# A change to a kernel

A Trainium2 kernel in raw Bass. Each change is traced through the code before it is run; then its result is given, and at the end why.

## The inputs

From the reference program:

~~~python
kernel_name = 'mk_adj_preln_d1_adj_r2_b7f4cd'
_drawn_inputs = setup_inputs
def setup_inputs(seed: int=0):
    np.random.seed(seed)
    _w = jnp.asarray
    def _rec_inputs():
        import jax
        import jax.numpy as jnp
        _gk = jax.random.key(seed)
        x = -0.0005207 + 1.001 * jax.random.normal(jax.random.fold_in(_gk, 1), (4096, 128), jnp.float32)
        _a = jax.random.bernoulli(jax.random.fold_in(_gk, 2), 0.00195312, (4096, 4096))
        _a = jnp.logical_or(_a, jnp.swapaxes(_a, -1, -2))
        _a = jnp.logical_or(_a, jnp.eye(4096, dtype=bool))
        _af = _a.astype(jnp.float32)
        adj = _af
        return (x, adj)
    x, adj = _rec_inputs()
    def _L0_gnn_setup():
        import jax, jax.numpy as jnp
        import numpy as np
        N = 4096
        EMB = 128
        EDGE_P = 0.004
        LN_EPS = 1e-05
        def _layernorm(h, g, b):
            mu = jnp.mean(h, axis=-1, keepdims=True)
            var = jnp.mean(jnp.square(h - mu), axis=-1, keepdims=True)
            return (h - mu) * jax.lax.rsqrt(var + LN_EPS) * g + b
        key = jax.random.key(seed)
        ks = jax.random.split(key, 10)
        x = jax.random.normal(ks[0], (N, EMB), dtype=jnp.float32)
        adj = (jax.random.uniform(ks[1], (N, N)) < EDGE_P).astype(jnp.float32)
        adj = jnp.fill_diagonal(adj, 1.0, inplace=False)
        s = 1.0 / np.sqrt(EMB)
        W1 = jax.random.normal(ks[2], (EMB, EMB), dtype=jnp.float32) * s
        b1 = jax.random.normal(ks[3], (EMB,), dtype=jnp.float32) * s
        W2 = jax.random.normal(ks[4], (EMB, EMB), dtype=jnp.float32) * s
        b2 = jax.random.normal(ks[5], (EMB,), dtype=jnp.float32) * s
        W3 = jax.random.normal(ks[6], (EMB, EMB), dtype=jnp.float32) * s
        b3 = jax.random.normal(ks[7], (EMB,), dtype=jnp.float32) * s
        ones = jnp.ones((EMB,), jnp.float32)
        zeros = jnp.zeros((EMB,), jnp.float32)
        return {'x': x, 'adj': adj, 'W1': W1, 'b1': b1, 'W2': W2, 'b2': b2, 'W3': W3, 'b3': b3, 'g1': ones, 'be1': zeros, 'g2': ones, 'be2': zeros, 'g3': ones, 'be3': zeros}
    _L0_gnn_all = _L0_gnn_setup()
    _L0_gnn_in = {k: v for k, v in _L0_gnn_all.items() if k in ('W1', 'b1', 'W2', 'b2', 'W3', 'b3', 'g1', 'be1', 'g2', 'be2', 'g3', 'be3')}
    del _L0_gnn_all
    return {'x': x, 'adj': adj, 'L0_gnn_W1': _L0_gnn_in['W1'], 'L0_gnn_b1': _L0_gnn_in['b1'], 'L0_gnn_W2': _L0_gnn_in['W2'], 'L0_gnn_b2': _L0_gnn_in['b2'], 'L0_gnn_W3': _L0_gnn_in['W3'], 'L0_gnn_b3': _L0_gnn_in['b3'], 'L0_gnn_g1': _L0_gnn_in['g1'], 'L0_gnn_be1': _L0_gnn_in['be1'], 'L0_gnn_g2': _L0_gnn_in['g2'], 'L0_gnn_be2': _L0_gnn_in['be2'], 'L0_gnn_g3': _L0_gnn_in['g3'], 'L0_gnn_be3': _L0_gnn_in['be3']}
def setup_inputs(seed=0):
    import zlib
    import numpy as np
    out = dict(_drawn_inputs(seed))
    spreads = {'L0_gnn_g1': (1.0, 0.2),
     'L0_gnn_be1': (0.0, 0.1),
     'L0_gnn_g2': (1.0, 0.2),
     'L0_gnn_be2': (0.0, 0.1),
     'L0_gnn_g3': (1.0, 0.2),
     'L0_gnn_be3': (0.0, 0.1)}
    factors = {}
    for name, (base, spread) in spreads.items():
        noise = np.random.default_rng([zlib.crc32(name.encode()), seed]).standard_normal(out[name].shape)
        drawn = base * np.exp(spread * noise) if base else spread * noise
        out[name] = jnp.asarray(drawn.astype(out[name].dtype))
    for name, factor in factors.items():
        out[name] = (out[name] * factor).astype(out[name].dtype)
    return out
~~~

## The kernel

This version passes the check below.

~~~python
from contextlib import ExitStack
import concourse.bass as bass
from concourse import mybir
FP32 = mybir.dt.float32
FP16 = mybir.dt.float16
FP8 = mybir.dt.float8e4
FP8W = mybir.dt.float8e5
I32 = mybir.dt.int32
ALU = mybir.AluOpType
ACT = mybir.ActivationFunctionType
AX = mybir.AxisListType
P = 128
N = 4096
E = 128
T = N // P
CW = 512
NC = N // CW
TC = CW // P
LAYERS = 3
EPS = 1e-5
HS_SCALE = 4096.0
UNIT = 2048
UPB = N // UNIT
UNITS = T * UPB
SLOTS = 4
NA = 6
PRO_BANK, SYM_BANK = 6, 7
XPARTS = 4
DIGITS = 8
GROUPS = []
_used = DIGITS + 1
for _k in range(T):
    _need = _k // TC + 1
    if _used + _need > DIGITS:
        GROUPS.append([])
        _used = 0
    GROUPS[-1].append((_k, _used))
    _used += _need
GROUP_ENDS = {g[-1][0]: n for n, g in enumerate(GROUPS)}
GROUP_STARTS = {g[0][0]: n for n, g in enumerate(GROUPS)}
FIRST_DIGIT = {k: d for g in GROUPS for k, d in g}
ITEMS = [(l, c, c * TC, TC) for l in range(LAYERS) for c in range(NC)]
_l, _c, _t, _n = ITEMS.pop()
ITEMS += [(_l, _c, _t, _n // 2), (_l, _c - 2, _t + _n // 2, _n // 2)]
LAST = 2 * NC
PACE, N_LAG, H_LAG = 12, 23, 26
WIDE = 4
FIRST_AT = [0] * NA + [(q - NA + 1) * T for q in range(NA, NC)]
FIRST_AT += [(NC - NA + max(WIDE, q - NC + 1)) * T for q in range(NC, LAST)]
FIRST_AT += [FIRST_AT[-1] + max(2, q - LAST + 1) * T for q in range(LAST, len(ITEMS))]
BACK_AT = []
for _q, _f in enumerate(FIRST_AT):
    BACK_AT.append(max(_f + 3, BACK_AT[-1] + (PACE if _q < LAST else 4) if BACK_AT else 0))
RUNS = [[0]]
for _q in range(1, LAST):
    if BACK_AT[_q] > BACK_AT[_q - 1] + H_LAG:
        RUNS.append([])
    RUNS[-1].append(_q)
EV_EXACT = 0
EV_SYM = EV_EXACT + UNITS
EV_LO = EV_SYM + len(GROUPS)
EV_END = EV_LO + LAYERS * T
_NORM = ["y", "stats", "moments", "variance", "rstd", "centred"]
_NEXT = ["n_transposed", "nT_copied", "projected", "h", "h_kept", "h_scaled", "hs_stored"]
_LAYER = ["row_transposed", "rowT_copied", "summed", "dinv_fetched", "residual_fetched", "scaled"]
STEPS = ([["dinv_fetched"] + _NORM + ["n"] + _NEXT]
         + [_LAYER + _NORM + ["gained", "n"] + _NEXT] * (LAYERS - 1)
         + [_LAYER + _NORM + ["gained", "n", "result"]])
def tile_begins(stage, i):
    return i * len(STEPS[stage]) + (1 + T * sum(len(STEPS[s]) for s in range(stage)))
def after(stage, i, step):
    return tile_begins(stage, i) + (STEPS[stage].index(step) + 1)
def general_sync(nc, sp, m):
    for stage in range(LAYERS + 1):
        with sp.Fori(0, T) as i:
            sp.wait_ge(m.step, tile_begins(stage, i))
            if stage:
                sp.dma_start(m.row[:, :], m.adj[bass.ts(i, P), :]).then_inc(m.row_in, 16)
            if stage in (0, LAYERS):
                sp.dma_start(m.xt[:, :], m.x[bass.ts(i, P), :]).then_inc(m.x_in, 16)
            if stage == LAYERS:
                sp.wait_ge(m.step, after(stage, i, "result"))
                sp.dma_start(m.out[bass.ts(i, P), :], m.result[:, :]).then_inc(m.stored, 16)
    sp.wait_ge(m.stored, 16 * T)
def general_tensor(nc, pe, m):
    for stage in range(LAYERS + 1):
        with pe.Fori(0, T) as i:
            if stage:
                pe.wait_ge(m.row_in, (i + (stage - 1) * T + 1) * 16)
                for k in range(T):
                    last = nc.tensor.transpose(m.bank[k // TC][:, (k % TC) * P:(k % TC + 1) * P],
                                               m.row[:, k * P:(k + 1) * P], m.ident[:, :])
                last.then_inc(m.step, 1)
                pe.wait_ge(m.step, after(stage, i, "rowT_copied"))
                for k in range(T):
                    last = nc.tensor.matmul(m.bank[0][:, 0:E], m.rowT[:, k, :], m.hs[(stage - 1) % 2][:, k, :],
                                            start=(k == 0), stop=(k == T - 1))
                last.then_inc(m.step, 1)
            if stage < LAYERS:
                pe.wait_ge(m.step, after(stage, i, "n"))
                nc.tensor.transpose(m.bank[1][:, 0:P], m.n[:, :], m.ident[:, :]).then_inc(m.step, 1)
                pe.wait_ge(m.step, after(stage, i, "nT_copied"))
                nc.tensor.matmul(m.bank[2][:, 0:E], m.nT[:, :], m.w[:, stage, :], start=True,
                                 stop=True).then_inc(m.step, 1)
def general_scalar(nc, act, m):
    for stage in range(LAYERS + 1):
        with act.Fori(0, T) as i:
            if stage:
                act.wait_ge(m.step, after(stage, i, "row_transposed"))
                for c in range(NC):
                    last = nc.scalar.activation(m.rowT[:, c * TC:(c + 1) * TC, :], m.tiles(m.bank[c][:, :]), ACT.Copy)
                last.then_inc(m.step, 1)
            if stage < LAYERS:
                act.wait_ge(m.step, after(stage, i, "n_transposed"))
                nc.scalar.activation(m.nT[:, :], m.bank[1][:, 0:P], ACT.Copy).then_inc(m.step, 1)
def general_pool(nc, pool, m):
    for stage in range(LAYERS + 1):
        with pool.Fori(0, T) as i:
            pool.wait_ge(m.step, after(stage, i, "moments"))
            nc.gpsimd.tensor_tensor(m.var[:, :], m.mv[:, 1:2], m.eps[:, :], ALU.add).then_inc(m.step, 1)
            pool.wait_ge(m.step, after(stage, i, "variance"))
            nc.gpsimd.tensor_tensor(m.rstd[:, :], m.var[:, :], m.mhalf[:, 0:1], ALU.pow).then_inc(m.step, 1)
def general_vector(nc, dve, m):
    def carry():
        nc.vector.memset(m.carrier[:, :], 0.0)
    nc.vector.memset(m.eps[:, :], EPS).then_inc(m.step, 1)
    for stage in range(LAYERS + 1):
        with dve.Fori(0, T) as i:
            def then(ins, step):
                ins.then_inc(m.step, 1)
                dve.wait_ge(m.step, after(stage, i, step))
            if stage:
                dve.wait_ge(m.step, after(stage, i, "summed"))
                carry()
                then(nc.vector.tensor_copy(m.dinv_i[:, :], m.dinv[:, bass.ds(i, 1)]), "dinv_fetched")
                carry()
                then(nc.vector.tensor_copy(m.res_i[:, :], m.res[:, bass.ds(i, 1), :]), "residual_fetched")
                then(nc.vector.tensor_scalar(m.y[:, :], m.bank[0][:, 0:E], m.dinv_i[:, :], 0.0, ALU.mult, ALU.max),
                     "scaled")
                then(nc.vector.tensor_tensor(m.y[:, :], m.y[:, :], m.res_i[:, :], ALU.add), "y")
            else:
                dve.wait_ge(m.x_in, (i + 1) * 16)
                dve.wait_ge(m.step, tile_begins(stage, i))
                carry()
                then(nc.vector.tensor_copy(m.dinv_i[:, :], m.dinv[:, bass.ds(i, 1)]), "dinv_fetched")
                then(nc.vector.tensor_copy(m.y[:, :], m.xt[:, :]), "y")
            then(nc.vector.bn_stats(m.st[:, :], m.y[:, :]), "stats")
            carry()
            then(nc.vector.bn_aggr(m.mv[:, :], m.st[:, :]), "moments")
            dve.wait_ge(m.step, after(stage, i, "rstd"))
            then(nc.vector.tensor_scalar(m.y[:, :], m.y[:, :], m.mv[:, 0:1], m.rstd[:, :], ALU.subtract, ALU.mult),
                 "centred")
            if stage:
                then(nc.vector.tensor_tensor(m.y[:, :], m.y[:, :], m.g[:, stage - 1, :], ALU.mult), "gained")
                then(nc.vector.tensor_tensor(m.n[:, :], m.y[:, :], m.be[:, stage - 1, :], ALU.add), "n")
            else:
                then(nc.vector.tensor_scalar(m.n[:, :], m.y[:, :], 0.0, None, ALU.max), "n")
            if stage < LAYERS:
                dve.wait_ge(m.step, after(stage, i, "projected"))
                then(nc.vector.tensor_tensor(m.h[:, :], m.bank[2][:, 0:E], m.b[:, stage, :], ALU.add), "h")
                kept = m.n if stage else m.h
                carry()
                then(nc.vector.tensor_copy(m.res[:, bass.ds(i, 1), :], kept[:, :]), "h_kept")
                then(nc.vector.tensor_scalar(m.h[:, :], m.h[:, :], m.dinv_i[:, :], None, ALU.mult), "h_scaled")
                carry()
                then(nc.vector.tensor_copy(m.hs[stage % 2][:, bass.ds(i, 1), :], m.h[:, :]), "hs_stored")
            else:
                dve.wait_ge(m.x_in, (i + T + 1) * 16)
                then(nc.vector.tensor_tensor(m.result[:, :], m.n[:, :], m.xt[:, :], ALU.add), "result")
def build(nc, x, adj, w, b, g, be, out):
    x_v = x.rearrange("(t p) e -> p t e", p=P)
    out_v = out.rearrange("(t p) e -> p t e", p=P)
    adj_v = adj.rearrange("(t p) n -> t p n", p=P)
    ctx = ExitStack()
    with ctx:
        def sb(name, shape, dt):
            return ctx.enter_context(nc.sbuf_tensor(name, shape, dt))
        def sem(name):
            return ctx.enter_context(nc.semaphore(name))
        adj8 = sb("adj8", [P, T, N], FP8)
        stage = sb("stage", [P, SLOTS * UNIT], FP32)
        nres = sb("nres", [P, T, E], FP32)
        hs_a = sb("hs_a", [P, T, 2, E], FP16)
        ident = sb("ident", [P, P], FP32)
        wplus = sb("wplus", [P, DIGITS, P], FP8W)
        wminus = sb("wminus", [P, DIGITS, P], FP8W)
        zeros = sb("zeros", [P, P], FP8W)
        w_sb = sb("w_sb", [P, LAYERS, E], FP32)
        b_bc = sb("b_bc", [P, LAYERS, E], FP32)
        g_bc = sb("g_bc", [P, LAYERS, E], FP32)
        be_bc = sb("be_bc", [P, LAYERS, E], FP32)
        junk = sb("junk", [P, 2, UNIT], FP8)
        evidence = sb("evidence", [P, EV_END], FP32)
        rs_part = sb("rs_part", [P, T, UPB], FP32)
        rowsum = sb("rowsum", [P, T], FP32)
        dinv = sb("dinv", [P, T], FP32)
        dinv_in = sb("dinv_in", [P, T], FP32)
        dinv_out = sb("dinv_out", [P, T], FP32)
        mhalf = sb("mhalf", [P, TC], FP32)
        ones = sb("ones", [P, 1], FP32)
        st0 = sb("st0", [P, TC, 6], FP32)
        mv0 = sb("mv0", [P, TC, 2], FP32)
        var0 = sb("var0", [P, TC], FP32)
        rstd0 = sb("rstd0", [P, T], FP32)
        st = sb("st", [P, TC, 6], FP32)
        mv = sb("mv", [P, 2, TC, 2], FP32)
        vare = sb("vare", [P, 2, TC], FP32)
        rstd = sb("rstd", [P, 2, TC], FP32)
        nmean = sb("nmean", [P, 2, TC], FP32)
        nmr = sb("nmr", [P, 2, TC], FP32)
        ev_sum = sb("ev_sum", [P, 1], FP32)
        clean = sb("clean", [1, 1], I32)
        x_sb = adj8[:, T - 4:T, :].rearrange("p a n -> p (a n)").bitcast(FP32).rearrange("p (t e) -> p t e", e=E)
        xT = adj8[:, T - 5:T - 4, :].rearrange("p a n -> p (a n)").bitcast(FP32).rearrange("p (s n) -> p s n", n=CW)
        hs_b = stage[:, 0:N].bitcast(FP16).rearrange("p (t h e) -> p t h e", h=2, e=E)
        xb = stage[:, 0:N].rearrange("p (t e) -> p t e", e=E)
        def epi(n):
            return stage[:, N + 2 * n * CW:N + 2 * (n + 1) * CW].rearrange("p (s n) -> p s n", n=CW)
        reluT, nT, yb, hb = epi(0), epi(1), epi(2), epi(3)
        hs_of = [hs_a, hs_b, hs_a]
        bank = [ctx.enter_context(nc.psum_tensor(f"bank{i}", [P, CW], FP32)) for i in range(NC)]
        def tiles(ap):
            return ap.rearrange("p (t e) -> p t e", e=E)
        x_in = [sem(f"x_in{i}") for i in range(XPARTS)]
        params_in = sem("params_in")
        x_again = sem("x_again")
        slot_in = [sem(f"slot_in{i}") for i in range(SLOTS)]
        ident_0 = sem("ident_0")
        ident_ok = sem("ident_ok")
        const_ok = sem("const_ok")
        converted = sem("converted")
        checked = sem("checked")
        pool_step = sem("pool_step")
        dinv_ok = sem("dinv_ok")
        dout_ok = sem("dout_ok")
        stat0 = sem("stat0")
        mv0_ok = sem("mv0_ok")
        rstd0_ok = sem("rstd0_ok")
        relu0_ok = sem("relu0_ok")
        xT_ps = sem("xT_ps")
        xT_ok = sem("xT_ok")
        h1_ps = sem("h1_ps")
        h1_ok = sem("h1_ok")
        hi1_ok = sem("hi1_ok")
        lo1_ok = sem("lo1_ok")
        sym_ps = sem("sym_ps")
        sym_read = sem("sym_read")
        acc_done = sem("acc_done")
        relu_ok = sem("relu_ok")
        back_ps = sem("back_ps")
        y_ok = sem("y_ok")
        stat_ok = sem("stat_ok")
        mv_ok = sem("mv_ok")
        rstd_ok = sem("rstd_ok")
        nmean_ok = sem("nmean_ok")
        z_ok = sem("z_ok")
        zg_ok = sem("zg_ok")
        n_ok = sem("n_ok")
        nT_ps = sem("nT_ps")
        nT_ok = sem("nT_ok")
        h_ps = sem("h_ps")
        h_ok = sem("h_ok")
        hi_ok = sem("hi_ok")
        lo_ok = sem("lo_ok")
        xb_ok = sem("xb_ok")
        ev_step = sem("ev_step")
        ev_ps = sem("ev_ps")
        clean_ok = sem("clean_ok")
        out_done = sem("out_done")
        class General:
            pass
        m = General()
        taken = [0]
        def room(cols):
            first = taken[0]
            taken[0] += cols
            return adj8[:, :, :].rearrange("p t n -> p (t n)").bitcast(FP32)[:, first:taken[0]]
        m.x, m.adj, m.out = x, adj, out
        m.row = room(N)
        m.rowT = room(N).rearrange("p (t n) -> p t n", n=P)
        m.hs = [room(N).rearrange("p (t n) -> p t n", n=E) for _ in range(2)]
        m.xt, m.y, m.res_i, m.n, m.nT, m.h, m.result = (room(E) for _ in range(7))
        m.dinv_i, m.var, m.rstd, m.eps, m.carrier = (room(1) for _ in range(5))
        m.st, m.mv = room(6), room(2)
        m.res, m.dinv, m.ident, m.mhalf = nres, dinv, ident, mhalf
        m.w, m.b, m.g, m.be, m.bank, m.tiles = w_sb, b_bc, g_bc, be_bc, bank, tiles
        m.step = sem("general_step")
        m.row_in = sem("general_row_in")
        m.x_in = sem("general_x_in")
        m.stored = sem("general_stored")
        def unless_clean(eng):
            eng.wait_ge(clean_ok, 1)
            verdict = eng.alloc_register()
            eng.reg_load(verdict, clean[0:1, 0:1])
            return eng.If_eq(verdict, 0)
        block = ctx.enter_context(nc.Block())
        @block.sync
        def _(sp):
            for u in range(UNITS):
                s = u % SLOTS
                if u >= SLOTS:
                    sp.wait_ge(converted, u - SLOTS + 1)
                    sp.wait_ge(checked, u - SLOTS + 1)
                c0 = (u % UPB) * UNIT
                sp.dma_start(stage[:, s * UNIT:(s + 1) * UNIT],
                             adj_v[u // UPB, :, c0:c0 + UNIT]).then_inc(slot_in[s], 16)
            sp.wait_ge(acc_done, 2 * NC)
            sp.dma_start(xb, x_v).then_inc(x_again, 16)
            for q in range(LAST, len(ITEMS)):
                _, _, t0, nt = ITEMS[q]
                sp.wait_ge(n_ok, q + 1)
                sp.dma_start(out_v[:, t0:t0 + nt, :], nres[:, t0:t0 + nt, :]).then_inc(out_done, 16)
            sp.wait_ge(out_done, 16 * (len(ITEMS) - LAST))
            with unless_clean(sp):
                general_sync(nc, sp, m)
        @block.gpsimd
        def _(pool):
            steps = [0]
            def chain(ins):
                steps[0] += 1
                ins.then_inc(pool_step, 1)
                pool.wait_ge(pool_step, steps[0])
            nc.gpsimd.memset(ident[:, :], 0.0).then_inc(ident_0, 1)
            nc.gpsimd.memset(mhalf[:, :], -0.5)
            nc.gpsimd.memset(ones[:, :], 1.0)
            pool.wait_ge(ident_0, 1)
            nc.gpsimd.affine_select(out=ident[:, :], in_=ident[:, :], compare_op=ALU.not_equal, fill=1.0,
                                    base=0, pattern=[[-1, P]], channel_multiplier=1).then_inc(ident_ok, 1)
            pool.wait_ge(ident_ok, 1)
            def rstd_of_x(i):
                pool.wait_ge(mv0_ok, i + 1)
                chain(nc.gpsimd.tensor_scalar(var0[:, :], mv0[:, :, 1], EPS, None, ALU.add))
                nc.gpsimd.tensor_tensor(rstd0[:, i * TC:(i + 1) * TC], var0[:, :], mhalf[:, :],
                                        ALU.pow).then_inc(rstd0_ok, 1)
            rstd_of_x(0)
            for k in range(T):
                if k % TC == 0 and k // TC + 1 < NC:
                    rstd_of_x(k // TC + 1)
                pool.wait_ge(converted, UPB * (k + 1))
                chain(nc.gpsimd.tensor_tensor(rowsum[:, k:k + 1], rs_part[:, k, 0:1], rs_part[:, k, 1:2], ALU.add))
                chain(nc.gpsimd.tensor_tensor(dinv[:, k:k + 1], rowsum[:, k:k + 1], mhalf[:, 0:1], ALU.pow))
                nc.gpsimd.tensor_scalar(dinv_in[:, k:k + 1], dinv[:, k:k + 1], HS_SCALE, None,
                                        ALU.mult).then_inc(dinv_ok, 1)
            nc.gpsimd.tensor_scalar(dinv_out[:, :], dinv[:, :], 1.0 / HS_SCALE, None, ALU.mult).then_inc(dout_ok, 1)
            def shift(q):
                l, _, t0, nt = ITEMS[q]
                pool.wait_ge(zg_ok, q + 1)
                nc.gpsimd.tensor_tensor(nres[:, t0:t0 + nt, :], tiles(yb[:, q % 2, :])[:, 0:nt, :],
                                        be_bc[:, l:l + 1, :].to_broadcast([P, nt, E]), ALU.add).then_inc(n_ok, 1)
            for q in range(len(ITEMS)):
                l, _, _, nt = ITEMS[q]
                if q == LAST:
                    pool.wait_ge(x_again, 16)
                    nc.gpsimd.tensor_tensor(xb, xb, be_bc[:, LAYERS - 1:LAYERS, :].to_broadcast([P, T, E]),
                                            ALU.add).then_inc(xb_ok, 1)
                pool.wait_ge(mv_ok, q + 1)
                if q >= 2:
                    pool.wait_ge(z_ok, q - 1)
                chain(nc.gpsimd.tensor_scalar(vare[:, q % 2, 0:nt], mv[:, q % 2, 0:nt, 1], EPS, None, ALU.add))
                last = nc.gpsimd.tensor_tensor(rstd[:, q % 2, 0:nt], vare[:, q % 2, 0:nt], mhalf[:, 0:nt], ALU.pow)
                if q < LAST:
                    chain(last)
                    pool.wait_ge(nmean_ok, q + 1)
                    last = nc.gpsimd.tensor_tensor(nmr[:, q % 2, :], nmean[:, q % 2, :], rstd[:, q % 2, :], ALU.mult)
                last.then_inc(rstd_ok, 1)
                if q < LAST:
                    shift(q)
            with unless_clean(pool):
                general_pool(nc, pool, m)
        @block.scalar
        def _(act):
            tx = T // XPARTS
            for i in range(XPARTS):
                act.dma_start(x_sb[:, i * tx:(i + 1) * tx, :], x_v[:, i * tx:(i + 1) * tx, :]).then_inc(x_in[i], 16)
                if i == 0:
                    for l in range(LAYERS):
                        act.dma_start(w_sb[:, l, :], w[l]).then_inc(params_in, 16)
                        act.dma_start(b_bc[:, l, :], b[l].partition_broadcast(P)).then_inc(params_in, 16)
                        act.dma_start(g_bc[:, l, :], g[l].partition_broadcast(P)).then_inc(params_in, 16)
                        act.dma_start(be_bc[:, l, :], be[l].partition_broadcast(P)).then_inc(params_in, 16)
            def convert(u):
                s, k, c0 = u % SLOTS, u // UPB, (u % UPB) * UNIT
                act.wait_ge(slot_in[s], 16 * (u // SLOTS + 1))
                if k == T - 5:
                    act.wait_ge(h1_ps, NC)
                if k == T - 4:
                    act.wait_ge(xT_ps, NC)
                nc.scalar.activation(adj8[:, k, c0:c0 + UNIT], stage[:, s * UNIT:(s + 1) * UNIT], ACT.Copy,
                                     accum_out=rs_part[:, k, u % UPB:u % UPB + 1],
                                     saturate=False).then_inc(converted, 1)
            def copy_xT(i):
                act.wait_ge(xT_ps, i + 1)
                if i >= 2:
                    act.wait_ge(h1_ps, i - 1)
                nc.scalar.activation(xT[:, i % 2, :], bank[PRO_BANK][:, :], ACT.Copy).then_inc(xT_ok, 1)
            def high_1(k):
                act.wait_ge(dinv_ok, k + 1)
                act.wait_ge(h1_ok, k // TC + 1)
                nc.scalar.activation(hs_a[:, k, 0, :], nres[:, k, :], ACT.Copy,
                                     scale=dinv_in[:, k:k + 1]).then_inc(hi1_ok, 1)
            def read_sym(n):
                act.wait_ge(sym_ps, n + 1)
                nc.scalar.activation(bank[SYM_BANK][:, :], bank[SYM_BANK][:, :], ACT.Abs,
                                     accum_out=evidence[:, EV_SYM + n:EV_SYM + n + 1]).then_inc(sym_read, 1)
            copy_xT(0)
            for k in range(T):
                convert(UPB * k)
                if k:
                    high_1(k - 1)
                convert(UPB * k + 1)
                if k % TC == 1 and k // TC + 1 < NC:
                    copy_xT(k // TC + 1)
                if k and k - 1 in GROUP_ENDS:
                    read_sym(GROUP_ENDS[k - 1])
            high_1(T - 1)
            read_sym(len(GROUPS) - 1)
            def relu_out(q):
                _, bk, _, nt = ITEMS[q]
                act.wait_ge(acc_done, q + 1)
                if q == 0:
                    act.wait_ge(checked, UNITS)
                if q >= 2:
                    act.wait_ge(back_ps, q - 1)
                nc.scalar.activation(reluT[:, q % 2, 0:nt * P], bank[bk][:, 0:nt * P], ACT.Relu).then_inc(relu_ok, 1)
            def standardise(q):
                act.wait_ge(rstd_ok, q + 1)
                y = tiles(yb[:, q % 2, :])
                for t in range(TC):
                    last = nc.scalar.activation(y[:, t, :], y[:, t, :], ACT.Identity, bias=nmr[:, q % 2, t:t + 1],
                                                scale=rstd[:, q % 2, t:t + 1])
                last.then_inc(z_ok, 1)
            def copy_nT(q):
                act.wait_ge(nT_ps, q + 1)
                if q >= 2:
                    act.wait_ge(h_ps, q - 1)
                nc.scalar.activation(nT[:, q % 2, :], bank[ITEMS[q][1]][:, :], ACT.Copy).then_inc(nT_ok, 1)
            def high(q):
                l, _, t0, nt = ITEMS[q]
                act.wait_ge(h_ok, q + 1)
                for t in range(nt):
                    k = t0 + t
                    last = nc.scalar.activation(hs_of[l + 1][:, k, 0, :], tiles(hb[:, q % 2, :])[:, t, :], ACT.Copy,
                                                scale=dinv_in[:, k:k + 1])
                last.then_inc(hi_ok, 1)
            for run in RUNS:
                ahead = 2 if run[0] == 0 else 1
                for q in run[:ahead]:
                    relu_out(q)
                for q in range(run[0], run[-1] + 3):
                    if q - 2 in run:
                        high(q - 2)
                    if q in run:
                        standardise(q)
                    if q + ahead in run:
                        relu_out(q + ahead)
                    if q - 1 in run:
                        copy_nT(q - 1)
            for q in range(LAST, len(ITEMS)):
                relu_out(q)
            with unless_clean(act):
                general_scalar(nc, act, m)
        @block.vector
        def _(dve):
            def check(u):
                s = u % SLOTS
                dve.wait_ge(slot_in[s], 16 * (u // SLOTS + 1))
                if u >= 2:
                    dve.wait_ge(checked, u - 1)
                src = stage[:, s * UNIT:(s + 1) * UNIT]
                nc.vector.scalar_tensor_tensor(out=junk[:, u % 2, :], in0=src, scalar=1.0, in1=src,
                                               op0=ALU.is_equal, op1=ALU.not_equal,
                                               accum_out=evidence[:, EV_EXACT + u:EV_EXACT + u + 1],
                                               saturate=False).then_inc(checked, 1)
            def norm_x(i):
                if i % (NC // XPARTS) == 0:
                    dve.wait_ge(x_in[i // (NC // XPARTS)], 16)
                for t in range(TC):
                    last = nc.vector.bn_stats(st0[:, t, :], x_sb[:, i * TC + t, :])
                last.then_inc(stat0, 1)
                dve.wait_ge(stat0, i + 1)
                if i:
                    dve.wait_ge(rstd0_ok, i)
                for t in range(TC):
                    last = nc.vector.bn_aggr(mv0[:, t, :], st0[:, t, :])
                last.then_inc(mv0_ok, 1)
                dve.wait_ge(mv0_ok, i + 1)
                for t in range(TC):
                    xt = x_sb[:, i * TC + t, :]
                    last = nc.vector.tensor_scalar(xt, xt, mv0[:, t, 0:1], 0.0, ALU.subtract, ALU.max)
                last.then_inc(relu0_ok, 1)
            def h_1(i):
                dve.wait_ge(h1_ps, i + 1)
                dve.wait_ge(rstd0_ok, i + 1)
                for t in range(TC):
                    k = i * TC + t
                    last = nc.vector.scalar_tensor_tensor(out=nres[:, k, :], in0=tiles(bank[PRO_BANK][:, :])[:, t, :],
                                                          scalar=rstd0[:, k:k + 1], in1=b_bc[:, 0, :],
                                                          op0=ALU.mult, op1=ALU.add)
                last.then_inc(h1_ok, 1)
            def low_1(k):
                dve.wait_ge(hi1_ok, k + 1)
                nc.vector.scalar_tensor_tensor(out=hs_a[:, k, 1, :], in0=nres[:, k, :], scalar=dinv_in[:, k:k + 1],
                                               in1=hs_a[:, k, 0, :], op0=ALU.mult, op1=ALU.subtract,
                                               accum_out=evidence[:, EV_LO + k:EV_LO + k + 1]).then_inc(lo1_ok, 1)
            dve.wait_ge(ident_ok, 1)
            nc.vector.memset(zeros[:, :], 0.0)
            for d in range(DIGITS):
                nc.vector.tensor_scalar(wplus[:, d, :], ident[:, :], float(4 ** d), None, ALU.mult, saturate=False)
                last = nc.vector.tensor_scalar(wminus[:, d, :], ident[:, :], -float(4 ** d), None, ALU.mult,
                                               saturate=False)
            last.then_inc(const_ok, 1)
            check(0)
            check(1)
            norm_x(0)
            for k in range(T):
                if k:
                    check(UPB * k)
                    low_1(k - 1)
                    check(UPB * k + 1)
                else:
                    dve.wait_ge(params_in, 16 * 4 * LAYERS)
                    h_1(0)
                if k % TC == 0 and k // TC + 1 < NC:
                    norm_x(k // TC + 1)
                if k % TC == 2 and k // TC + 1 < NC:
                    h_1(k // TC + 1)
            low_1(T - 1)
            dve.wait_ge(dout_ok, 1)
            def residual(q):
                l, bk, t0, nt = ITEMS[q]
                dve.wait_ge(back_ps, q + 1)
                if 2 <= q < LAST:
                    dve.wait_ge(n_ok, q - 1)
                y = tiles(yb[:, q % 2, :])
                for t in range(nt):
                    k = t0 + t
                    last = nc.vector.scalar_tensor_tensor(out=y[:, t, :], in0=tiles(bank[bk][:, :])[:, t, :],
                                                          scalar=dinv_out[:, k:k + 1], in1=nres[:, k, :],
                                                          op0=ALU.mult, op1=ALU.add)
                last.then_inc(y_ok, 1)
                dve.wait_ge(y_ok, q + 1)
                for t in range(nt):
                    last = nc.vector.bn_stats(st[:, t, :], y[:, t, :])
                last.then_inc(stat_ok, 1)
                dve.wait_ge(stat_ok, q + 1)
                if q >= 2:
                    dve.wait_ge(rstd_ok, q - 1)
                for t in range(nt):
                    last = nc.vector.bn_aggr(mv[:, q % 2, t, :], st[:, t, :])
                last.then_inc(mv_ok, 1)
                if q < LAST:
                    dve.wait_ge(mv_ok, q + 1)
                    nc.vector.tensor_scalar(nmean[:, q % 2, :], mv[:, q % 2, :, 0], -1.0, None,
                                            ALU.mult).then_inc(nmean_ok, 1)
            def gain(q):
                l, _, _, nt = ITEMS[q]
                y = tiles(yb[:, q % 2, :])[:, 0:nt, :]
                dve.wait_ge(z_ok, q + 1)
                nc.vector.tensor_tensor(y, y, g_bc[:, l:l + 1, :].to_broadcast([P, nt, E]), ALU.mult).then_inc(zg_ok, 1)
            def result(q):
                _, _, t0, nt = ITEMS[q]
                y = tiles(yb[:, q % 2, :])
                dve.wait_ge(rstd_ok, q + 1)
                for t in range(nt):
                    last = nc.vector.tensor_scalar(y[:, t, :], y[:, t, :], mv[:, q % 2, t, 0:1],
                                                   rstd[:, q % 2, t:t + 1], ALU.subtract, ALU.mult)
                last.then_inc(z_ok, 1)
                gain(q)
                dve.wait_ge(zg_ok, q + 1)
                dve.wait_ge(xb_ok, 1)
                nc.vector.tensor_tensor(nres[:, t0:t0 + nt, :], y[:, 0:nt, :], xb[:, t0:t0 + nt, :],
                                        ALU.add).then_inc(n_ok, 1)
            def bias(q):
                l, bk, _, nt = ITEMS[q]
                dve.wait_ge(h_ps, q + 1)
                nc.vector.tensor_tensor(tiles(hb[:, q % 2, :]), tiles(bank[bk][:, :]),
                                        b_bc[:, l + 1:l + 2, :].to_broadcast([P, nt, E]), ALU.add).then_inc(h_ok, 1)
            def low(q):
                l, _, t0, nt = ITEMS[q]
                hs = hs_of[l + 1]
                dve.wait_ge(h_ok, q + 1)
                dve.wait_ge(hi_ok, q + 1)
                for t in range(nt):
                    k = t0 + t
                    ev = EV_LO + (l + 1) * T + k
                    last = nc.vector.scalar_tensor_tensor(out=hs[:, k, 1, :], in0=tiles(hb[:, q % 2, :])[:, t, :],
                                                          scalar=dinv_in[:, k:k + 1], in1=hs[:, k, 0, :],
                                                          op0=ALU.mult, op1=ALU.subtract,
                                                          accum_out=evidence[:, ev:ev + 1])
                last.then_inc(lo_ok, 1)
            for run in RUNS:
                for q in range(run[0], run[-1] + 3):
                    if q in run:
                        residual(q)
                    if q - 2 in run:
                        bias(q - 2)
                    if q - 1 in run:
                        gain(q - 1)
                    if q - 2 in run:
                        low(q - 2)
            dve.wait_ge(lo_ok, LAST)
            dve.wait_ge(sym_read, len(GROUPS))
            nc.vector.tensor_scalar(evidence[:, EV_LO:EV_END], evidence[:, EV_LO:EV_END], 0.0, None,
                                    ALU.mult).then_inc(ev_step, 1)
            dve.wait_ge(ev_step, 1)
            nc.vector.tensor_reduce(ev_sum[:, :], evidence[:, :], AX.X, ALU.add).then_inc(ev_step, 1)
            for q in range(LAST, len(ITEMS)):
                residual(q)
                result(q)
                if q == LAST + 2:
                    dve.wait_ge(ev_ps, 1)
                    nc.vector.tensor_scalar(clean[:, :], bank[NC - 1][0:1, 0:1], 0.0, None,
                                            ALU.is_equal).then_inc(clean_ok, 1)
            with unless_clean(dve):
                dve.wait_ge(out_done, 16 * (len(ITEMS) - LAST))
                general_vector(nc, dve, m)
        @block.tensor
        def _(pe):
            def transpose_x(i):
                pe.wait_ge(relu0_ok, i + 1)
                if i:
                    pe.wait_ge(h1_ok, i)
                for t in range(TC):
                    last = nc.tensor.transpose(bank[PRO_BANK][:, t * P:(t + 1) * P], x_sb[:, i * TC + t, :], ident[:, :])
                last.then_inc(xT_ps, 1)
            def project_x(i):
                pe.wait_ge(xT_ok, i + 1)
                for t in range(TC):
                    last = nc.tensor.matmul(bank[PRO_BANK][:, t * E:(t + 1) * E], xT[:, i % 2, t * P:(t + 1) * P],
                                            w_sb[:, 0, :], start=True, stop=True)
                last.then_inc(h1_ps, 1)
            def symmetry(k):
                pe.wait_ge(converted, UPB * (k + 1))
                if k in GROUP_STARTS:
                    if GROUP_STARTS[k]:
                        pe.wait_ge(sym_read, GROUP_STARTS[k])
                    nc.tensor.matmul(bank[SYM_BANK][:, :], zeros[:, :], adj8[:, 0, 0:CW],
                                     start=True, stop=False)
                for j0 in range(0, k + 1, TC):
                    d = FIRST_DIGIT[k] + j0 // TC
                    j1 = min(j0 + TC, k + 1)
                    for j in range(j0, j1):
                        nc.tensor.matmul(bank[SYM_BANK][:, (j - j0) * P:(j - j0 + 1) * P],
                                         adj8[:, j, k * P:(k + 1) * P], wplus[:, d, :], start=False, stop=False)
                    last = nc.tensor.matmul(bank[SYM_BANK][:, 0:(j1 - j0) * P], wminus[:, d, :],
                                            adj8[:, k, j0 * P:j1 * P], start=False,
                                            stop=(k in GROUP_ENDS and j1 == k + 1))
                if k in GROUP_ENDS:
                    last.then_inc(sym_ps, 1)
            def accumulate(qs, k):
                hs = hs_of[ITEMS[qs[0]][0]]
                for part in range(2):
                    for q in qs:
                        _, bk, t0, nt = ITEMS[q]
                        last = nc.tensor.matmul(bank[bk][:, 0:nt * P], hs[:, k, part, :],
                                                adj8[:, k, t0 * P:(t0 + nt) * P],
                                                start=(k == 0 and part == 0), stop=(k == T - 1 and part == 1))
                        if k == T - 1 and part == 1:
                            last.then_inc(acc_done, 1)
            def back(q):
                _, bk, _, nt = ITEMS[q]
                pe.wait_ge(relu_ok, q + 1)
                for t in range(nt):
                    last = nc.tensor.transpose(bank[bk][:, t * P:(t + 1) * P], reluT[:, q % 2, t * P:(t + 1) * P],
                                               ident[:, :])
                last.then_inc(back_ps, 1)
            def transpose_n(q):
                _, bk, t0, nt = ITEMS[q]
                pe.wait_ge(n_ok, q + 1)
                for t in range(nt):
                    last = nc.tensor.transpose(bank[bk][:, t * P:(t + 1) * P], nres[:, t0 + t, :], ident[:, :])
                last.then_inc(nT_ps, 1)
            def project(q):
                l, bk, _, nt = ITEMS[q]
                pe.wait_ge(nT_ok, q + 1)
                for t in range(nt):
                    last = nc.tensor.matmul(bank[bk][:, t * E:(t + 1) * E], nT[:, q % 2, t * P:(t + 1) * P],
                                            w_sb[:, l + 1, :], start=True, stop=True)
                last.then_inc(h_ps, 1)
            pe.wait_ge(ident_ok, 1)
            transpose_x(0)
            pe.wait_ge(params_in, 16 * 4 * LAYERS)
            project_x(0)
            pe.wait_ge(const_ok, 1)
            for k in range(T):
                if k:
                    pe.wait_ge(lo1_ok, k)
                    accumulate(range(NA), k - 1)
                if k % TC == 1 and k // TC + 1 < NC:
                    transpose_x(k // TC + 1)
                symmetry(k)
                if k % TC == 1 and k // TC + 1 < NC:
                    project_x(k // TC + 1)
            pe.wait_ge(lo1_ok, T)
            accumulate(range(NA), T - 1)
            due = {}
            for q in range(len(ITEMS) - 1):
                due.setdefault(BACK_AT[q], []).append((back, q))
                if q < LAST:
                    due.setdefault(BACK_AT[q] + N_LAG, []).append((transpose_n, q))
                    due.setdefault(BACK_AT[q] + H_LAG, []).append((project, q))
            g = 0
            def products(qs, k):
                nonlocal g
                accumulate(qs, k)
                for _ in qs:
                    g += 1
                    for step, q in due.pop(g, ()):
                        step(q)
            for q in range(NA, NC):
                if q == PRO_BANK:
                    pe.wait_ge(h1_ok, NC)
                if q == SYM_BANK:
                    pe.wait_ge(sym_read, len(GROUPS))
                for k in range(T):
                    products([q], k)
            for e in range(NC):
                pe.wait_ge(lo_ok, e + 1)
                for k in range(e * TC, (e + 1) * TC):
                    if e:
                        products(list(range(NC, NC + min(e, WIDE))), k)
                if e < WIDE:
                    for k in range((e + 1) * TC):
                        products([NC + e], k)
            for q in range(NC + WIDE, LAST):
                for k in range(T):
                    products([q], k)
            for k in range(T):
                if k % TC == 0:
                    pe.wait_ge(lo_ok, NC + k // TC + 1)
                products([LAST, LAST + 1], k)
            for q in range(LAST + 2, len(ITEMS)):
                if q == LAST + 3:
                    pe.wait_ge(ev_step, 2)
                    nc.tensor.matmul(bank[NC - 1][0:1, 0:1], ev_sum[:, :], ones[:, :], start=True,
                                     stop=True).then_inc(ev_ps, 1)
                if ITEMS[q][1] == NC - 1:
                    pe.wait_ge(clean_ok, 1)
                if q == len(ITEMS) - 1:
                    pe.wait_ge(y_ok, q - 2)
                for k in range(T):
                    products([q], k)
            assert not due, due
            back(len(ITEMS) - 1)
            with unless_clean(pe):
                general_tensor(nc, pe, m)
_PARAMS = ["W", "b", "g", "be"]
def kernel(**inputs):
    import numpy as _np
    import concourse.bacc as _bacc
    from concourse import mybir as _mybir
    from concourse.bass_utils import run_bass_kernel_spmd as _run
    nc = _bacc.Bacc("TRN2", target_bir_lowering=False, num_devices=1)
    arrays, aps = {}, {}
    for name in ["x", "adj"] + [f"L0_gnn_{p}{l + 1}" for p in _PARAMS for l in range(LAYERS)]:
        a = _np.ascontiguousarray(inputs[name])
        arrays[f"in_{name}"] = a
        aps[name] = nc.dram_tensor(f"in_{name}", a.shape, _mybir.dt.from_np(a.dtype), kind="ExternalInput").ap()
    out = nc.dram_tensor("out_0", (N, E), _mybir.dt.float32, kind="ExternalOutput").ap()
    w, b, g, be = ([aps[f"L0_gnn_{p}{l + 1}"] for l in range(LAYERS)] for p in _PARAMS)
    build(nc, aps["x"], aps["adj"], w, b, g, be, out)
    r = _run(nc, [arrays], core_ids=[0])
    return r.results[0]["out_0"]
~~~

## The check

Each version is built for the chip and then run in the instruction-level simulator with its race detector on. The run must end, and the outputs must be finite and agree with the reference within bounds. A version can fail by a data race, a semaphore race, a deadlock, NaN or inf, wrong values, a read of memory that it has not written, or a refusal by the build. The simulator fills memory that was never written with NaN and refuses most reads of bytes that still belong to an earlier tile. The race detector takes semaphore waits and drains, with what follows from them, as order. Queue order serves between TensorE's matmuls and transposes, except in the row-tile case below; on another engine it does not order a compute instruction's write after an earlier compute instruction's read, whatever the distance. It also counts as data races, when nothing orders them, two engines on one PSUM bank and 32-partition quadrant, reads included; two matmuls from different row tiles of one tiling mode into one bank and quadrant; and two Pool instructions in which different Q7 cores both read or both write the same 16 partitions, the cores being counted from each operand's start partition. A wait on an engine's compute instruction covers its earlier compute instructions. Most reads of SBUF or PSUM bytes last written under another tensor's name are refused, padding included.

## Change 1, to the kernel above

~~~diff
--- before.py
+++ after.py
@@ -43,7 +43,7 @@
 _l, _c, _t, _n = ITEMS.pop()
 ITEMS += [(_l, _c, _t, _n // 2), (_l, _c - 2, _t + _n // 2, _n // 2)]
 LAST = 2 * NC
-PACE, N_LAG, H_LAG = 12, 23, 26
+PACE, N_LAG, H_LAG = 14, 23, 28
 WIDE = 4
 FIRST_AT = [0] * NA + [(q - NA + 1) * T for q in range(NA, NC)]
 FIRST_AT += [(NC - NA + max(WIDE, q - NC + 1)) * T for q in range(NC, LAST)]
@@ -447,14 +447,17 @@
                 for q in run[:ahead]:
                     relu_out(q)
                 for q in range(run[0], run[-1] + 3):
+                    early = q in run and q + ahead in run and FIRST_AT[q + ahead] <= BACK_AT[q]
+                    if early:
+                        relu_out(q + ahead)
                     if q - 2 in run:
                         high(q - 2)
                     if q in run:
                         standardise(q)
-                    if q + ahead in run:
-                        relu_out(q + ahead)
                     if q - 1 in run:
                         copy_nT(q - 1)
+                    if q + ahead in run and not early:
+                        relu_out(q + ahead)
             for q in range(LAST, len(ITEMS)):
                 relu_out(q)
             with unless_clean(act):
~~~

### Trace

1. The diff, in order.
 - Hunk 1: `PACE` 12→14 and `H_LAG` 26→28, with `N_LAG` kept at 23. This alters `BACK_AT`, the `due` table of the PE stream, and `RUNS`, which the scalar and vector streams both walk.
 - Hunk 2: in the scalar run loop, `relu_out(q + ahead)` goes first when `early` holds, otherwise after `copy_nT(q - 1)`. It touches `reluT`, `relu_ok`, and the waits on `acc_done` and `back_ps`. No buffer or shape changes.

2. Tables. `FIRST_AT` does not depend on the constants: q0–5 are 0, q6 32, q7 64, q8–11 192, q12 224, q13 256, q14 288, q15 320, q16 and q17 384. `BACK_AT` becomes 3, 17, 31, 45, 59, 73, 87, 101 for q0–7. Then q8 195, q9 209, q10 223, q11 237, q12 max(227, 251)=251, q13 max(259, 265)=265, q14 max(291, 279)=291, q15 323.

3. `RUNS` splits where `BACK_AT[_q] > BACK_AT[_q - 1] + H_LAG`. At q8, 195 > 129 splits. At q14, 291 > 293 is false, so there is no split. At q15, 323 > 319 splits. The runs are [0..7], [8..14], [15]. With the old constants q13 was 259 and 291 > 285 did split, so q14 stood alone.

4. First run: does `project(0)` at 31 sharing a count with `back(2)` at 31 jam? `due` is filled in q order, so `project(0)` comes first. It needs `copy_nT(0)`, in scalar iteration 1, behind `relu_out(3)` (`back(1)` at 17) and `standardise(1)`. `transpose_n(0)` at 26 needs `gain(0)`, in vector iteration 1 after `residual(1)`, which also needs only `back(1)`. All of that precedes 31, so it flows.

5. Middle of that run, q=5: FIRST_AT[7]=64 <= 73, so `relu_out(7)` is early. It waits on `acc_done` 8 (count 64) and `back(5)` (73). `high(3)` behind it needs `project(3)`, also at 73. The PE passes `lo_ok` 2 at count 68 because `project(1)` and `back(3)` were at 45. `lo_ok` 4 at count 100 needs `low(3)`, hence `project(3)` and `back(5)`, both at 73. `lo_ok` 8 at 176 needs `project(7)` at 129. No cycle here.

6. Does moving `relu_out` overwrite `reluT` early? Its own `act.wait_ge(back_ps, q - 1)` still holds slot q % 2 until `back(q-2)` has read it. That closes the buffer reuse.

7. Second run, `ahead` = 1. `early` holds for q=8..11 (192, 192, 192, 224 against 195, 209, 223, 237). It fails at q=12 (256 against 251) and q=13 (288 against 265). At q=13 `copy_nT(12)` comes before `relu_out(14)`, so `project(12)` at 279 is not held behind `acc_done` 15 at 288. The scalar order is sound there.

8. Vector order in the merged run: is `gain(q-1)` always reachable before `transpose_n(q-1)`? Each iteration runs `residual(q)` first, then `bias(q - 2)`, then `gain(q - 1)`. So `gain(q-1)` needs `back(q)`, and `back(q)` must precede `transpose_n(q-1)` on the PE. For q=12, `back` at 251 precedes `transpose_n(11)` at 260. For q=13, 265 precedes `transpose_n(12)` at 274. For q=14, `transpose_n(13)` is due at 265+23=288, while `back(14)` is due at 291: the order is reversed.

9. Following it. At count 288 the PE executes `pe.wait_ge(n_ok, 14)`. The only fourteenth increment is Pool's `shift(13)`, which waits on `zg_ok` 14. That comes from `gain(13)`, in vector iteration 14. Ahead of it on the same queue stands `residual(14)`, with `dve.wait_ge(back_ps, 15)`. The fifteenth `back_ps` is `back(14)`, three products after the blocked wait on the PE. `relu_out(14)` may finish, since `acc_done` 15 was raised at 288, but that frees nothing. The Trainium skill's PSUM page says MATMULs start and complete in program order and that VectorE's queue is strict FIFO, so neither queue steps round its blocked wait.

10. Under the old run split, iteration 14 held no `residual(14)`, so `gain(13)` did not depend on `back(14)`. The merge is what adds that edge.

11. Remaining place: q17 starts in bank 1 at count 320. `transpose_n(10)` at 246 had waited on `gain(10)`, which stands after `bias(9)`, so that bank was read out. It lies beyond the stop anyway.

12. Weighing: one fault was found, a PE–vector cycle at count 288, fixed by program order on every schedule and met before any output is stored. The forecast is a hang.

Verdict before the run: it deadlocks (chance of passing: 3 in 100).

### Result

The version deadlocked.

~~~text
DeadlockException: Deadlock detected!
simulate(): machine quiescent with 49 timeline(s) still parked — deadlock:
  core 0 I-1387: parked on SemWait { wait: SyncWait { sync_type: semaphore, id: 144, ant_name: Some("h_ok"), wait_mode: sem_ge_imm, wait_value: Some(13), wait_reg: None }, receive_overhead_ns: 8 }
  core 0 I-2374: parked on SemWait { wait: SyncWait { sync_type: semaphore, id: 132, ant_name: Some("back_ps"), wait_mode: sem_ge_imm, wait_value: Some(15), wait_reg: None }, receive_overhead_ns: 11 }
  core 0 I-237: parked on SemWait { wait: SyncWait { sync_type: semaphore, id: 130, ant_name: Some("acc_done"), wait_mode: sem_ge_imm, wait_value: Some(16), wait_reg: None }, receive_overhead_ns: 0 }
[cut]
~~~

## Trying a fix

Step 9 found it: `back_ps` 15 is `residual(14)`, `h_ok` 13 is `high(12)` behind it, and `acc_done` 16 is the sync queue. A repair must put `transpose_n(13)` after `back(14)` at 291; splitting instead strands `back(14)` before `project(13)` at 293. `N_LAG` 27 gives 292.

~~~diff
--- before.py
+++ after.py
@@ -44,5 +44,5 @@
 ITEMS += [(_l, _c, _t, _n // 2), (_l, _c - 2, _t + _n // 2, _n // 2)]
 LAST = 2 * NC
-PACE, N_LAG, H_LAG = 14, 23, 28
+PACE, N_LAG, H_LAG = 14, 27, 28
 WIDE = 4
 FIRST_AT = [0] * NA + [(q - NA + 1) * T for q in range(NA, NC)]
~~~

`back(14)` at 291 now frees `residual(14)`, `gain(13)` and so `transpose_n(13)` at 292, with `project(13)` at 293. Gaps inside runs are 14 or 26, all below 27. The risk is the single count left for `copy_nT`; its predecessors need only earlier steps, and `project(q)` still precedes `back(q + 2)` in `due`. Buffers and waits are unchanged, so a pass is likely, barring a race hidden behind the stop. Chance of passing: 90 in 100.

The patched version passed the check.

The run confirms that with `N_LAG` at 27 no cycle is left in the simulator; the patched version was not run on a chip. The patch cures the fault by moving `transpose_n` and keeps the merged run. It gives up room: `copy_nT` has one count before `project`, not five. The `RUNS` test still ignores `N_LAG`, so a gap of 27 or 28 would block again. The try's "must" is too strong: a split run in which `project(13)` comes before `back(14)`, as before the change, also avoids this cycle.

## Why change 1 failed

Two neighbouring items may share a run only if the later item's `back` comes before the earlier item's `transpose_n` on the PE. The code decides this, with the PSUM page's rule that VectorE's queue is strict FIFO and MATMULs run in program order. Before the change, 291 > 285 split the run, and `project(13)` at 285 came before `back(14)`. A chip would hang too (not run).

The trace in hindsight. The forecast was right. Steps 8 and 9 decided it, and step 3's 291 > 293 explains the merge. These steps hold, and the patched version bears them out: the run stays merged, every `transpose_n` moves four counts later, and among the steps in `due` only `transpose_n(13)` and `back(14)` change order.

The message also shows `high(12)` stopped, a consequence that the trace did not list. The PE's own wait is not in the printed part; it follows from the code. The moved `relu_out` plays no part in the reported cycle.

To carry over. When lags or paces feed both a due table and a rule that groups work into runs, recompute each boundary of the grouping. Where two neighbouring items share a run, check that the later one's `back` still precedes the earlier one's `transpose_n` on the PE.
